# Two-row VectorE outer products over an eight-slot product ring, with the row double-buffering and load groups resized to match

A Trainium2 kernel in raw Bass, reviewed for correctness before it was run.

## The reference

~~~python
import numpy as np
import jax
import jax.numpy as jnp
def _softmax(x, axis=-1):
    return jax.nn.softmax(x, axis=axis)
def _gelu(x):
    return jax.nn.gelu(x, approximate=True)
def _silu(x):
    return jax.nn.silu(x)
def _sigmoid(x):
    return jax.nn.sigmoid(x)
def _layernorm(x, axis=-1, eps=1e-05):
    m = jnp.mean(x, axis=axis, keepdims=True)
    v = jnp.var(x, axis=axis, keepdims=True)
    return (x - m) / jnp.sqrt(v + eps)
def _scatter_add(tgt, idx, src, axis=0):
    return tgt.at[idx].add(src)
def _segment_sum(src, seg, n):
    return jax.ops.segment_sum(src, seg, n)
kernel_name = 'mk_dlrm_tower_d1_rec_r8_2c91ea'
def setup_inputs(seed: int=0):
    np.random.seed(seed)
    _w = jnp.asarray
    def _rec_inputs():
        import jax
        import jax.numpy as jnp
        _tk = jax.random.key(seed)
        dense_ctx = jax.random.normal(jax.random.fold_in(_tk, 190), (1024, 16), jnp.float32)
        ids = jnp.stack([jax.random.randint(jax.random.fold_in(_tk, 200 + f), (1024,), 0, v, jnp.int32) for f, v in enumerate([1250, 125000, 1000, 125000, 1000, 12500, 1250, 1000, 1000, 125000, 1000, 1000, 1250, 125000, 1000, 12500, 125000, 1000, 1250, 125000, 12500, 1000, 1250, 12500, 12500, 125000, 1000, 1000, 1000, 1250, 12500, 12500])], axis=1)
        tbl_0 = 0.05 * jax.random.normal(jax.random.fold_in(_tk, 500 + 0), (1250, 16), jnp.float32)
        tbl_1 = 0.05 * jax.random.normal(jax.random.fold_in(_tk, 500 + 1), (125000, 16), jnp.float32)
        tbl_2 = 0.05 * jax.random.normal(jax.random.fold_in(_tk, 500 + 2), (1000, 16), jnp.float32)
        tbl_3 = 0.05 * jax.random.normal(jax.random.fold_in(_tk, 500 + 3), (125000, 16), jnp.float32)
        tbl_4 = 0.05 * jax.random.normal(jax.random.fold_in(_tk, 500 + 4), (1000, 16), jnp.float32)
        tbl_5 = 0.05 * jax.random.normal(jax.random.fold_in(_tk, 500 + 5), (12500, 16), jnp.float32)
        tbl_6 = 0.05 * jax.random.normal(jax.random.fold_in(_tk, 500 + 6), (1250, 16), jnp.float32)
        tbl_7 = 0.05 * jax.random.normal(jax.random.fold_in(_tk, 500 + 7), (1000, 16), jnp.float32)
        tbl_8 = 0.05 * jax.random.normal(jax.random.fold_in(_tk, 500 + 8), (1000, 16), jnp.float32)
        tbl_9 = 0.05 * jax.random.normal(jax.random.fold_in(_tk, 500 + 9), (125000, 16), jnp.float32)
        tbl_10 = 0.05 * jax.random.normal(jax.random.fold_in(_tk, 500 + 10), (1000, 16), jnp.float32)
        tbl_11 = 0.05 * jax.random.normal(jax.random.fold_in(_tk, 500 + 11), (1000, 16), jnp.float32)
        tbl_12 = 0.05 * jax.random.normal(jax.random.fold_in(_tk, 500 + 12), (1250, 16), jnp.float32)
        tbl_13 = 0.05 * jax.random.normal(jax.random.fold_in(_tk, 500 + 13), (125000, 16), jnp.float32)
        tbl_14 = 0.05 * jax.random.normal(jax.random.fold_in(_tk, 500 + 14), (1000, 16), jnp.float32)
        tbl_15 = 0.05 * jax.random.normal(jax.random.fold_in(_tk, 500 + 15), (12500, 16), jnp.float32)
        tbl_16 = 0.05 * jax.random.normal(jax.random.fold_in(_tk, 500 + 16), (125000, 16), jnp.float32)
        tbl_17 = 0.05 * jax.random.normal(jax.random.fold_in(_tk, 500 + 17), (1000, 16), jnp.float32)
        tbl_18 = 0.05 * jax.random.normal(jax.random.fold_in(_tk, 500 + 18), (1250, 16), jnp.float32)
        tbl_19 = 0.05 * jax.random.normal(jax.random.fold_in(_tk, 500 + 19), (125000, 16), jnp.float32)
        tbl_20 = 0.05 * jax.random.normal(jax.random.fold_in(_tk, 500 + 20), (12500, 16), jnp.float32)
        tbl_21 = 0.05 * jax.random.normal(jax.random.fold_in(_tk, 500 + 21), (1000, 16), jnp.float32)
        tbl_22 = 0.05 * jax.random.normal(jax.random.fold_in(_tk, 500 + 22), (1250, 16), jnp.float32)
        tbl_23 = 0.05 * jax.random.normal(jax.random.fold_in(_tk, 500 + 23), (12500, 16), jnp.float32)
        tbl_24 = 0.05 * jax.random.normal(jax.random.fold_in(_tk, 500 + 24), (12500, 16), jnp.float32)
        tbl_25 = 0.05 * jax.random.normal(jax.random.fold_in(_tk, 500 + 25), (125000, 16), jnp.float32)
        tbl_26 = 0.05 * jax.random.normal(jax.random.fold_in(_tk, 500 + 26), (1000, 16), jnp.float32)
        tbl_27 = 0.05 * jax.random.normal(jax.random.fold_in(_tk, 500 + 27), (1000, 16), jnp.float32)
        tbl_28 = 0.05 * jax.random.normal(jax.random.fold_in(_tk, 500 + 28), (1000, 16), jnp.float32)
        tbl_29 = 0.05 * jax.random.normal(jax.random.fold_in(_tk, 500 + 29), (1250, 16), jnp.float32)
        tbl_30 = 0.05 * jax.random.normal(jax.random.fold_in(_tk, 500 + 30), (12500, 16), jnp.float32)
        tbl_31 = 0.05 * jax.random.normal(jax.random.fold_in(_tk, 500 + 31), (12500, 16), jnp.float32)
        _rk = jax.random.fold_in(_tk, 7)
        W_top1 = 0.0693375 * jax.random.normal(jax.random.fold_in(_tk, 801), (208, 512), jnp.float32)
        W_top2 = 0.0441942 * jax.random.normal(jax.random.fold_in(_tk, 802), (512, 256), jnp.float32)
        W_top3 = 0.0625 * jax.random.normal(jax.random.fold_in(_tk, 803), (256, 1), jnp.float32)
        b_top1 = jnp.zeros((512,), jnp.float32)
        b_top2 = jnp.zeros((256,), jnp.float32)
        return (dense_ctx, ids, tbl_0, tbl_1, tbl_2, tbl_3, tbl_4, tbl_5, tbl_6, tbl_7, tbl_8, tbl_9, tbl_10, tbl_11, tbl_12, tbl_13, tbl_14, tbl_15, tbl_16, tbl_17, tbl_18, tbl_19, tbl_20, tbl_21, tbl_22, tbl_23, tbl_24, tbl_25, tbl_26, tbl_27, tbl_28, tbl_29, tbl_30, tbl_31, W_top1, b_top1, W_top2, b_top2, W_top3)
    dense_ctx, ids, tbl_0, tbl_1, tbl_2, tbl_3, tbl_4, tbl_5, tbl_6, tbl_7, tbl_8, tbl_9, tbl_10, tbl_11, tbl_12, tbl_13, tbl_14, tbl_15, tbl_16, tbl_17, tbl_18, tbl_19, tbl_20, tbl_21, tbl_22, tbl_23, tbl_24, tbl_25, tbl_26, tbl_27, tbl_28, tbl_29, tbl_30, tbl_31, W_top1, b_top1, W_top2, b_top2, W_top3 = _rec_inputs()
    def _L0_rec_setup():
        import jax, jax.numpy as jnp
        import numpy as np
        B, M, D = (2048, 32, 16)
        LAYERS = [64, 64, 64]
        key = jax.random.key(seed)
        ks = jax.random.split(key, 4)
        inp = {'embeddings': jax.random.normal(ks[0], (B, M, D), dtype=jnp.float32)}
        hk_1 = M
        for i, hk in enumerate(LAYERS):
            scale = (2.0 / (M * hk_1 + hk)) ** 0.5
            inp[f'W{i}'] = jax.random.normal(ks[i + 1], (M, hk_1, hk), dtype=jnp.float32) * scale
            hk_1 = hk
        return inp
    _L0_rec_all = _L0_rec_setup()
    _L0_rec_in = {k: v for k, v in _L0_rec_all.items() if k in ('W0', 'W1', 'W2')}
    del _L0_rec_all
    return {'dense_ctx': dense_ctx, 'ids': ids, 'tbl_0': tbl_0, 'tbl_1': tbl_1, 'tbl_2': tbl_2, 'tbl_3': tbl_3, 'tbl_4': tbl_4, 'tbl_5': tbl_5, 'tbl_6': tbl_6, 'tbl_7': tbl_7, 'tbl_8': tbl_8, 'tbl_9': tbl_9, 'tbl_10': tbl_10, 'tbl_11': tbl_11, 'tbl_12': tbl_12, 'tbl_13': tbl_13, 'tbl_14': tbl_14, 'tbl_15': tbl_15, 'tbl_16': tbl_16, 'tbl_17': tbl_17, 'tbl_18': tbl_18, 'tbl_19': tbl_19, 'tbl_20': tbl_20, 'tbl_21': tbl_21, 'tbl_22': tbl_22, 'tbl_23': tbl_23, 'tbl_24': tbl_24, 'tbl_25': tbl_25, 'tbl_26': tbl_26, 'tbl_27': tbl_27, 'tbl_28': tbl_28, 'tbl_29': tbl_29, 'tbl_30': tbl_30, 'tbl_31': tbl_31, 'W_top1': W_top1, 'b_top1': b_top1, 'W_top2': W_top2, 'b_top2': b_top2, 'W_top3': W_top3, 'L0_rec_W0': _L0_rec_in['W0'], 'L0_rec_W1': _L0_rec_in['W1'], 'L0_rec_W2': _L0_rec_in['W2']}
def reference(dense_ctx, ids, tbl_0, tbl_1, tbl_2, tbl_3, tbl_4, tbl_5, tbl_6, tbl_7, tbl_8, tbl_9, tbl_10, tbl_11, tbl_12, tbl_13, tbl_14, tbl_15, tbl_16, tbl_17, tbl_18, tbl_19, tbl_20, tbl_21, tbl_22, tbl_23, tbl_24, tbl_25, tbl_26, tbl_27, tbl_28, tbl_29, tbl_30, tbl_31, W_top1, b_top1, W_top2, b_top2, W_top3, L0_rec_W0, L0_rec_W1, L0_rec_W2):
    import jax
    import jax.numpy as jnp
    def _L0_rec_ref(embeddings, W0, W1, W2):
        import jax, jax.numpy as jnp
        import numpy as np
        B, M, D = (2048, 32, 16)
        LAYERS = [64, 64, 64]
        x0 = embeddings
        xk = x0
        outs = []
        for W in (W0, W1, W2):
            xk = jax.nn.relu(jnp.einsum('bmd,bhd,mhk->bkd', x0, xk, W))
            outs.append(jnp.sum(xk, axis=2))
        return jnp.concatenate(outs, axis=1)
    e = jnp.stack([tbl_0[ids[:, 0]], tbl_1[ids[:, 1]], tbl_2[ids[:, 2]], tbl_3[ids[:, 3]], tbl_4[ids[:, 4]], tbl_5[ids[:, 5]], tbl_6[ids[:, 6]], tbl_7[ids[:, 7]], tbl_8[ids[:, 8]], tbl_9[ids[:, 9]], tbl_10[ids[:, 10]], tbl_11[ids[:, 11]], tbl_12[ids[:, 12]], tbl_13[ids[:, 13]], tbl_14[ids[:, 14]], tbl_15[ids[:, 15]], tbl_16[ids[:, 16]], tbl_17[ids[:, 17]], tbl_18[ids[:, 18]], tbl_19[ids[:, 19]], tbl_20[ids[:, 20]], tbl_21[ids[:, 21]], tbl_22[ids[:, 22]], tbl_23[ids[:, 23]], tbl_24[ids[:, 24]], tbl_25[ids[:, 25]], tbl_26[ids[:, 26]], tbl_27[ids[:, 27]], tbl_28[ids[:, 28]], tbl_29[ids[:, 29]], tbl_30[ids[:, 30]], tbl_31[ids[:, 31]]], axis=1)
    z = _L0_rec_ref(e, L0_rec_W0, L0_rec_W1, L0_rec_W2)
    z = z.reshape(z.shape[0], -1)
    h = jnp.concatenate([z, dense_ctx], axis=1)
    h = jnp.maximum(h @ W_top1 + b_top1, 0.0)
    h = jnp.maximum(h @ W_top2 + b_top2, 0.0)
    y = h @ W_top3
    return y
_drawn_inputs = setup_inputs
def setup_inputs(seed=0):
    import zlib
    import numpy as np
    out = dict(_drawn_inputs(seed))
    spreads = {'b_top1': (0.0, 2.0), 'b_top2': (0.0, 0.8)}
    factors = {'tbl_0': 8.0,
     'tbl_1': 8.0,
     'tbl_2': 8.0,
     'tbl_3': 8.0,
     'tbl_4': 8.0,
     'tbl_5': 8.0,
     'tbl_6': 8.0,
     'tbl_7': 8.0,
     'tbl_8': 8.0,
     'tbl_9': 8.0,
     'tbl_10': 8.0,
     'tbl_11': 8.0,
     'tbl_12': 8.0,
     'tbl_13': 8.0,
     'tbl_14': 8.0,
     'tbl_15': 8.0,
     'tbl_16': 8.0,
     'tbl_17': 8.0,
     'tbl_18': 8.0,
     'tbl_19': 8.0,
     'tbl_20': 8.0,
     'tbl_21': 8.0,
     'tbl_22': 8.0,
     'tbl_23': 8.0,
     'tbl_24': 8.0,
     'tbl_25': 8.0,
     'tbl_26': 8.0,
     'tbl_27': 8.0,
     'tbl_28': 8.0,
     'tbl_29': 8.0,
     'tbl_30': 8.0,
     'tbl_31': 8.0,
     'L0_rec_W0': 3.688,
     'L0_rec_W1': 8.0,
     'L0_rec_W2': 8.0,
     'dense_ctx': 7.483}
    for name, (base, spread) in spreads.items():
        noise = np.random.default_rng([zlib.crc32(name.encode()), seed]).standard_normal(out[name].shape)
        drawn = base * np.exp(spread * noise) if base else spread * noise
        out[name] = jnp.asarray(drawn.astype(out[name].dtype))
    for name, factor in factors.items():
        out[name] = (out[name] * factor).astype(out[name].dtype)
    return out
~~~

## The kernel before

This version passed the check below.

~~~python
import concourse.bass as bass
from concourse import mybir
from contextlib import ExitStack
def cin_tower_kernel(nc, dense_ctx, ids, tables, w_top1, b_top1, w_top2, b_top2, w_top3,
                     w_cin0, w_cin1, w_cin2, y_out):
    fp32, bf16, i32 = mybir.dt.float32, mybir.dt.bfloat16, mybir.dt.int32
    ALU, ACT = mybir.AluOpType, mybir.ActivationFunctionType
    P = 128
    BATCH, FIELDS = ids.shape
    EMB = tables[0].shape[1]
    HID = w_cin1.shape[2]
    CTX = dense_ctx.shape[1]
    TOP1, TOP2 = w_top1.shape[1], w_top2.shape[1]
    BT = P
    TILES = BATCH // BT
    PAR = 2
    HALF = 512
    N = 2 * HALF
    DQ = HALF // BT
    ND = N // BT
    PARTS = 3
    SK = PARTS * FIELDS
    ROWS = FIELDS * HID // P
    ROTS = 5
    RQ = P // FIELDS
    NROT = ROTS * RQ
    SYM = FIELDS - NROT
    DOUBLE = 12
    GROUPS = [(0, 4), (4, 4), (8, 4), (12, 2), (14, 2)]
    AHEAD = 4
    N0, C0 = ROWS - AHEAD, ROWS
    STEPS = 2 * ROWS
    RING = 4
    JOBS = [[] for _ in range(STEPS)]
    JOBS[C0 + 1].append(("stack", 0, 2))
    JOBS[C0 + 3].append(("field", 0, 2))
    ROT_AT = (C0 + 4, C0 + 7, C0 + 10, C0 + 13, STEPS)
    for k, at in enumerate(ROT_AT):
        JOBS[at % STEPS].append(("rot", k, 2 - at // STEPS))
    SUM0 = [[] for _ in range(STEPS)]
    SUM0_AT = (C0 + 6, C0 + 9, C0 + 12, C0 + 15, STEPS + 3)
    for k, at in enumerate(SUM0_AT):
        SUM0[at % STEPS].append((k, 2 - at // STEPS))
    PROLOGUE = [("stack", 0, 0), ("field", 0, 0)] + [("rot", k, 0) for k in range(ROTS)]
    SHARED = PROLOGUE[0:2]
    LATER = [("stack", 0, 1), ("field", 0, 1)]
    FIRST_JOBS = [[job for job in found if job[2] == 2] for found in JOBS]
    FIRST_SUM0 = [[(k, up) for k, up in found if up == 2] for found in SUM0]
    for k in range(ROTS):
        FIRST_JOBS[k].append(("rot", k, 1))
        FIRST_SUM0[2 + k].append((k, 1))
    EARLY = 24
    TOWER_AT = {6: 0, 9: 1, 12: 2, 15: 3}
    PERIODS = TILES * PAR
    def jobs_of(p, s):
        found = FIRST_JOBS[s] if p == 0 else JOBS[s]
        return [(kind, k, up) for kind, k, up in found if p is None or p + up < PERIODS]
    def sums_of(p, s):
        found = FIRST_SUM0[s] if p == 0 else SUM0[s]
        return [(k, up) for k, up in found if p is None or p + up < PERIODS]
    NUMBER = {}
    for kind, k, p in PROLOGUE + LATER:
        NUMBER[kind, k, p] = len(NUMBER)
    for p in range(PERIODS):
        for s in range(STEPS):
            for kind, k, up in jobs_of(p, s):
                NUMBER[kind, k, p + up] = len(NUMBER)
    PER_PERIOD = sum(len(x) for x in JOBS)
    def job_no(kind, k, p):
        return NUMBER[kind, k, p] if isinstance(p, int) else NUMBER[kind, k, 4] + (p - 4) * PER_PERIOD
    def job_buffer(kind, k, par, p):
        return job_no(kind, k, p if isinstance(p, int) else 4 + par) % 2
    def step_no(p, s, last=False):
        return p * STEPS + AHEAD + s - (AHEAD if last and s >= C0 else 0)
    def slot(par, t):
        return par * DOUBLE + t if t < DOUBLE else DOUBLE + t
    def gathered(n):
        return (n * FIELDS - EARLY) * 16
    def wait_for(eng, sem, value):
        if isinstance(value, int) and value <= 0:
            return
        eng.wait_ge(sem, value)
    with ExitStack() as ctx:
        def sb(name, shape, dt=fp32):
            return ctx.enter_context(nc.sbuf_tensor(name, shape, dt))
        def sem(name):
            return ctx.enter_context(nc.semaphore(name))
        w0 = sb("w0", [P, ROTS, HID])
        w1 = sb("w1", [P, ROWS, HID])
        w2 = sb("w2", [P, ROWS, HID])
        t1a = sb("t1a", [P, TOP1])
        t1b = sb("t1b", [HID + CTX, TOP1])
        t2 = sb("t2", [P, TOP1 // P, TOP2])
        t3 = sb("t3", [P, TOP2 // P])
        b1 = sb("b1", [P, TOP1 // P])
        b2 = sb("b2", [P, TOP2 // P])
        ident = sb("ident", [P, P])
        ident_h = sb("ident_h", [P, P], bf16)
        fold = sb("fold", [SK, FIELDS])
        unit = sb("unit", [SK, 2 * FIELDS], bf16)
        sel_rot = sb("sel_rot", [SK, ROTS, P], bf16)
        row_col = sb("row_col", [FIELDS, 2, HID])
        idx = sb("idx", [P, FIELDS], i32)
        emb = sb("emb", [P, FIELDS * EMB])
        zero = sb("zero", [P, 1])
        parts = sb("parts", [P, PARTS, FIELDS * EMB], bf16)
        dense = sb("dense", [P, CTX])
        stack = [sb(f"stack{n}", [SK, N], bf16) for n in range(2)]
        x3_field = sb("x3_field", [HID + FIELDS, N])
        x3, field = x3_field[0:HID, :], x3_field[HID:HID + FIELDS, :]
        rows = sb("rows", [P, DOUBLE + ROWS, N])
        squares = sb("squares", [P, ROTS, N])
        prod = sb("prod", [P, RING, N])
        x1 = [sb(f"x1{n}", [P, N]) for n in "ab"]
        x2 = sb("x2", [P, N])
        tmp = sb("tmp", [P, HALF + HALF // 2])
        rest = tmp[:, 0:FIELDS * EMB]
        half_sum = sb("half_sum", [P, 3, BT])
        za = sb("za", [P, BT])
        zb = sb("zb", [HID + CTX, BT])
        h1 = sb("h1", [P, TOP1 // P, BT])
        w0_mirror = h1[:, :, :].rearrange("p m b -> p (m b)")[:, 0:ROTS * HID].rearrange("p (t k) -> p t k", k=HID)
        h2 = sb("h2", [P, TOP2 // P, BT])
        yv = sb("yv", [1, BT])
        spread = [ctx.enter_context(nc.psum_tensor(f"spread{i}", [P, N], fp32)) for i in range(2)]
        acc0 = ctx.enter_context(nc.psum_tensor("acc0", [P, HALF], fp32))
        acc1 = [ctx.enter_context(nc.psum_tensor(f"acc1{n}", [P, HALF], fp32)) for n in "ab"]
        acc2 = ctx.enter_context(nc.psum_tensor("acc2", [P, HALF], fp32))
        tower = acc0
        w0_wide = nc.dram_tensor("w0_wide", [FIELDS, 2 * FIELDS, HID], fp32, kind="Internal").ap()
        w0_tall = nc.dram_tensor("w0_tall", [2 * FIELDS, FIELDS, HID], fp32, kind="Internal").ap()
        field_dram = nc.dram_tensor("field_dram", [2, FIELDS, N], fp32, kind="Internal").ap()
        s_wide = sem("s_wide")
        s_w0 = sem("s_w0")
        s_w12 = sem("s_w12")
        s_top = sem("s_top")
        s_idx = sem("s_idx")
        s_dense = sem("s_dense")
        s_ident0 = sem("s_ident0")
        s_ident = sem("s_ident")
        s_const = sem("s_const")
        s_sel = sem("s_sel")
        s_w0sum = sem("s_w0sum")
        s_early = sem("s_early")
        s_gather = sem("s_gather")
        s_first_split = sem("s_first_split")
        s_split = sem("s_split")
        s_add = [sem(f"s_add{n}") for n in range(1, 4)]
        s_parts = sem("s_parts")
        s_spread = sem("s_spread")
        s_copied = sem("s_copied")
        s_taken = sem("s_taken")
        s_prod = sem("s_prod")
        s_field = sem("s_field")
        s_rows = [sem(f"s_rows{g}") for g in range(len(GROUPS))]
        s_first = [sem(f"s_first{t}") for t in range(GROUPS[0][1])]
        s_sum0 = sem("s_sum0")
        s_w0loads = sem("s_w0loads")
        s_used = sem("s_used")
        s_x1 = sem("s_x1")
        s_x2 = sem("s_x2")
        s_x3 = sem("s_x3")
        s_sum1 = sem("s_sum1")
        s_sum2 = sem("s_sum2")
        s_sum3 = sem("s_sum3")
        s_last = sem("s_last")
        s_tower = sem("s_tower")
        s_act = sem("s_act")
        s_y = sem("s_y")
        block = ctx.enter_context(nc.Block())
        @block.sync
        def _(sp):
            def load_tile(i):
                if not (isinstance(i, int) and i == 0):
                    sp.wait_ge(s_gather, gathered(i))
                sp.dma_start(idx[:, :], ids[bass.ts(i, BT), :]).then_inc(s_idx, 16)
            def load_dense(i):
                sp.dma_start(dense[:, :], dense_ctx[bass.ts(i, BT), :]).then_inc(s_dense, 16)
            def store(i):
                sp.wait_ge(s_act, (i + 1) * 4)
                sp.dma_start(y_out[bass.ts(i, BT), :].rearrange("b o -> o b"), yv[:, :]).then_inc(s_y, 16)
                sp.wait_ge(s_y, (i + 1) * 16)
            def field_out(p, par):
                sp.wait_ge(s_copied, job_no("field", 0, p) + 1)
                if isinstance(p, int) and p == 0:
                    sp.wait_ge(s_taken, 2)
                sp.dma_start(field_dram[par, :, :], field[:, :]).then_inc(s_field, 16)
                sp.wait_ge(s_field, (p + 1) * 16)
            def spread_rows(par, t, count, done):
                for c in range(2):
                    src = bass.AP(field_dram.tensor, (par * FIELDS + 2 * t + c) * N,
                                  [[0, HID], [2 * N, count], [1, N]])
                    sp.dma_start(rows[c * HID:(c + 1) * HID, slot(par, t):slot(par, t) + count, :], src).then_inc(done, 16)
            def rows_in(p, par, groups):
                for g in groups:
                    t, count = GROUPS[g]
                    if t >= DOUBLE and not (isinstance(p, int) and p == 0):
                        sp.wait_ge(s_prod, step_no(p - 1, C0 + t + count - 1) + 1)
                    spread_rows(par, t, count, s_rows[g])
            load_tile(0)
            sp.dma_start(prod[0:FIELDS, 0:2, :].rearrange("a x y -> a (x y)"),
                         w_cin0.rearrange("a b k -> a (b k)")).then_inc(s_w0loads, 16)
            sp.dma_start(prod[0:FIELDS, 2:4, :].rearrange("b x y -> b (x y)").rearrange("b (a k) -> b a k", k=HID),
                         w_cin0.rearrange("a b k -> b a k")).then_inc(s_w0loads, 16)
            for c in range(2):
                sp.dma_start(w0_wide[:, c * FIELDS:(c + 1) * FIELDS, :], w_cin0).then_inc(s_wide, 16)
                sp.dma_start(w0_tall[c * FIELDS:(c + 1) * FIELDS, :, :], w_cin0).then_inc(s_wide, 16)
            load_dense(0)
            sp.dma_start(w1[:, :, :], w_cin1.rearrange("m h k -> (m h) k").rearrange("(t p) k -> p t k", p=P)).then_inc(s_w12, 16)
            sp.dma_start(w2[:, :, :], w_cin2.rearrange("m h k -> (m h) k").rearrange("(t p) k -> p t k", p=P)).then_inc(s_w12, 16)
            sp.wait_ge(s_wide, 64)
            for q in range(RQ):
                at = slice(q * FIELDS, (q + 1) * FIELDS)
                sp.dma_start(w0[at, :, :], bass.AP(w0_wide.tensor, q * HID, [
                    [(2 * FIELDS + 1) * HID, FIELDS], [RQ * HID, ROTS], [1, HID]])).then_inc(s_w0, 16)
                sp.dma_start(w0_mirror[at, :, :], bass.AP(w0_tall.tensor, q * FIELDS * HID, [
                    [(FIELDS + 1) * HID, FIELDS], [RQ * FIELDS * HID, ROTS], [1, HID]])).then_inc(s_w0, 16)
            sp.dma_start(t1a[:, :], w_top1[0:P, :]).then_inc(s_top, 16)
            sp.dma_start(t1b[:, :], w_top1[P:, :]).then_inc(s_top, 16)
            sp.dma_start(t2[:, :, :], w_top2.rearrange("(t p) n -> p t n", p=P)).then_inc(s_top, 16)
            sp.dma_start(t3[:, :], w_top3.rearrange("(t p) o -> p (t o)", p=P),
                         allow_slow_non_contiguous=True).then_inc(s_top, 16)
            sp.dma_start(b1[:, :], b_top1.rearrange("(t p) -> p t", p=P),
                         allow_slow_non_contiguous=True).then_inc(s_top, 16)
            sp.dma_start(b2[:, :], b_top2.rearrange("(t p) -> p t", p=P),
                         allow_slow_non_contiguous=True).then_inc(s_top, 16)
            load_tile(1)
            field_out(0, 0)
            for t in range(GROUPS[0][1]):
                spread_rows(0, t, 1, s_first[t])
            rows_in(0, 0, (1, 2, 3, 4))
            field_out(1, 1)
            rows_in(1, 1, (0, 1, 2))
            def ahead(p, par, last=False, tile=None):
                if not last:
                    field_out(p + 2, par)
                    rows_in(p + 2, par, (0,))
                rows_in(p + 1, 1 - par, (3, 4))
                if tile is not None:
                    load_tile(tile)
                if not last:
                    rows_in(p + 2, par, (1, 2))
            def turn(i, ids_too=True, first=False, last=False):
                ahead(i * PAR, 0, last)
                if not first:
                    store(i - 1)
                    load_dense(i)
                if not last:
                    ahead(i * PAR + 1, 1, tile=i + 3 if ids_too else None)
            load_tile(2)
            turn(0, first=True)
            with sp.Fori(1, TILES - 3) as i:
                turn(i)
            turn(TILES - 3, ids_too=False)
            turn(TILES - 2, ids_too=False)
            turn(TILES - 1, ids_too=False, last=True)
            store(TILES - 1)
        @block.gpsimd
        def _(pool):
            nc.gpsimd.memset(zero[:, :], 0.0).then_inc(s_ident0, 1)
            zeros = zero[:, :].to_broadcast([P, FIELDS * EMB])
            nc.gpsimd.memset(ident[:, :], 0.0).then_inc(s_ident0, 1)
            pool.wait_ge(s_ident0, 2)
            nc.gpsimd.affine_select(out=ident[:, :], in_=ident[:, :], compare_op=ALU.not_equal, fill=1.0,
                                    base=0, pattern=[[-1, P]], channel_multiplier=1).then_inc(s_ident, 1)
            def gather(i, fields):
                pool.drain()
                for f in fields:
                    pool.indirect_dma_start(
                        out=emb[:, f * EMB:(f + 1) * EMB], out_offset=None, in_=tables[f],
                        in_offset=bass.IndirectOffsetOnAxis(ap=idx[:, f:f + 1], axis=0)
                    ).then_inc(s_early if isinstance(i, int) and i == 0 and f < EARLY else s_gather, 16)
            def split(i):
                pool.drain()
                pool.wait_ge(s_gather, gathered(i + 1))
                pool.wait_ge(s_spread, job_no("stack", 0, (i - 1) * PAR + 1) + 1)
                nc.gpsimd.tensor_tensor(parts[:, 0, :], emb[:, :], zeros, ALU.add).then_inc(s_split, 1)
                pool.wait_ge(s_split, (i - 1) * 3 + 1)
                nc.gpsimd.tensor_tensor(rest[:, :], emb[:, :], parts[:, 0, :], ALU.subtract).then_inc(s_split, 1)
                pool.wait_ge(s_split, (i - 1) * 3 + 2)
                nc.gpsimd.tensor_tensor(parts[:, 1, :], rest[:, :], zeros, ALU.add).then_inc(s_split, 1)
                pool.wait_ge(s_split, (i - 1) * 3 + 3)
                nc.gpsimd.tensor_tensor(parts[:, 2, :], rest[:, :], parts[:, 1, :], ALU.subtract).then_inc(s_parts, 1)
            def sum_d(x, lo, layer, i, par, out, done):
                r = slice(lo, lo + HID)
                q = HALF // 2
                add, base = s_add[layer], i * 5 + 2 * par
                t = tmp
                nc.gpsimd.tensor_tensor(t[r, 0:HALF], x[r, 0:HALF], x[r, HALF:N], ALU.add).then_inc(add, 1)
                pool.wait_ge(add, base + 1)
                nc.gpsimd.tensor_tensor(t[r, HALF:HALF + q], t[r, 0:q], t[r, q:HALF], ALU.add).then_inc(add, 1)
                pool.wait_ge(add, base + 2)
                a, b = t[r, HALF:HALF + BT], t[r, HALF + BT:HALF + q]
                if par == 0:
                    nc.gpsimd.tensor_tensor(half_sum[r, layer, :], a, b, ALU.add).then_inc(done, 1)
                else:
                    nc.gpsimd.tensor_tensor(t[r, 0:BT], a, b, ALU.add).then_inc(add, 1)
                    pool.wait_ge(add, base + 3)
                    nc.gpsimd.tensor_tensor(out, t[r, 0:BT], half_sum[r, layer, :], ALU.add).then_inc(done, 1)
            def sum1(i, par, *also):
                pool.drain()
                for sem_, value in also:
                    pool.wait_ge(sem_, value)
                pool.wait_ge(s_x1, i * PAR + par + 1)
                sum_d(x1[par], 0, 0, i, par, za[0:HID, :], s_sum1)
            def sum2(i, par, *also):
                pool.drain()
                for sem_, value in also:
                    pool.wait_ge(sem_, value)
                pool.wait_ge(s_x2, i * PAR + par + 1)
                sum_d(x2, HID, 1, i, par, za[HID:P, :], s_sum2)
            def sum3(i, par, *also):
                pool.drain()
                for sem_, value in also:
                    pool.wait_ge(sem_, value)
                pool.wait_ge(s_x3, i * PAR + par + 1)
                sum_d(x3, 0, 2, i, par, zb[0:HID, :], s_sum3)
            def turn(i, more=True, last=False):
                sum3(i - 1, 1)
                if not last:
                    split(i + 1)
                sum1(i, 0)
                rest_of_turn(i, more)
            def rest_of_turn(i, more=True):
                if more:
                    sum2(i, 0, (s_idx, (i + 3) * 16))
                    gather(i + 2, range(0, FIELDS // 2))
                else:
                    sum2(i, 0)
                sum3(i, 0)
                sum1(i, 1)
                if more:
                    gather(i + 2, range(FIELDS // 2, FIELDS))
                sum2(i, 1)
            pool.wait_ge(s_idx, 16)
            gather(0, range(FIELDS))
            pool.wait_ge(s_idx, 32)
            pool.wait_ge(s_parts, 1)
            gather(1, range(FIELDS))
            sum1(0, 0)
            split(1)
            rest_of_turn(0)
            with pool.Fori(1, TILES - 2) as i:
                turn(i)
            turn(TILES - 2, more=False)
            turn(TILES - 1, more=False, last=True)
        @block.vector
        def _(dve):
            dve.wait_ge(s_ident, 1)
            nc.vector.tensor_copy(ident_h[:, :], ident[:, :])
            nc.vector.tensor_tensor(fold[:, :], ident[0:SK, 0:FIELDS], ident[0:SK, FIELDS:2 * FIELDS],
                                    ALU.add).then_inc(s_const, 1)
            dve.wait_ge(s_const, 1)
            for c in range(2):
                nc.vector.tensor_tensor(unit[:, c * FIELDS:(c + 1) * FIELDS], fold[:, :],
                                        ident[0:SK, 2 * FIELDS:3 * FIELDS], ALU.add).then_inc(s_const, 1)
            dve.wait_ge(s_const, 3)
            for j in range(NROT):
                nc.vector.tensor_tensor(sel_rot[:, j // RQ, (j % RQ) * FIELDS:(j % RQ + 1) * FIELDS],
                                        unit[:, 0:FIELDS], unit[:, j:j + FIELDS], ALU.add).then_inc(s_sel, 1)
            dve.wait_ge(s_w0, 2 * RQ * 16)
            for q in range(RQ):
                at = slice(q * FIELDS, (q + 1) * FIELDS)
                ts = [t for t in range(ROTS) if 1 <= t * RQ + q <= SYM]
                span = slice(ts[0], ts[-1] + 1)
                last = nc.vector.tensor_tensor(w0[at, span, :], w0[at, span, :], w0_mirror[at, span, :], ALU.add)
            last.then_inc(s_const, 1)
            dve.wait_ge(s_w0loads, 32)
            for c in range(2):
                nc.vector.tensor_reduce(row_col[:, c, :], prod[0:FIELDS, 2 * c:2 * c + 2, :]
                                        .rearrange("a x y -> a (x y)").rearrange("a (b k) -> a k b", k=HID),
                                        mybir.AxisListType.X, ALU.add).then_inc(s_const, 1)
            dve.wait_ge(s_const, 6)
            nc.vector.tensor_scalar(w0[:, :, :], w0[:, :, :], 0.5, None, ALU.mult).then_inc(s_const, 1)
            nc.vector.tensor_tensor(row_col[:, 0, :], row_col[:, 0, :], row_col[:, 1, :], ALU.add).then_inc(s_const, 1)
            dve.wait_ge(s_const, 8)
            nc.vector.scalar_tensor_tensor(out=w0[0:FIELDS, 0, :], in0=row_col[:, 0, :], scalar=-0.125,
                                           in1=w0[0:FIELDS, 0, :], op0=ALU.mult, op1=ALU.add).then_inc(s_w0sum, 1)
            def outer(p, par, layer, t, n):
                if layer == 1:
                    if isinstance(p, int) and p == 0 and t < GROUPS[0][1]:
                        dve.wait_ge(s_first[t], 32)
                    else:
                        for g, (start, _) in enumerate(GROUPS):
                            if t == start:
                                dve.wait_ge(s_rows[g], (p + 1 if g > 0 else p) * 32)
                if layer == 1 and t == 0:
                    dve.wait_ge(s_x1, p + 1)
                if layer == 2 and t == 0:
                    dve.wait_ge(s_x2, p + 1)
                wait_for(dve, s_used, n - RING + 1)
                nc.vector.tensor_tensor(prod[:, t % RING, :], rows[:, slot(par, t), :],
                                        x1[par][:, :] if layer == 1 else x2[:, :], ALU.mult).then_inc(s_prod, 1)
            def period(i, par, last=False):
                p = i * PAR + par
                for t in range(AHEAD, ROWS):
                    outer(p, par, 1, t, step_no(p, t - AHEAD))
                if not last:
                    for t in range(AHEAD):
                        outer(p + 1, 1 - par, 1, t, step_no(p, N0 + t))
                for t in range(ROWS):
                    outer(p, par, 2, t, step_no(p, C0 + t, last))
            dve.wait_ge(s_early, EARLY * 16)
            for step, cols in enumerate((slice(0, EARLY * EMB), slice(EARLY * EMB, FIELDS * EMB))):
                if step == 1:
                    dve.wait_ge(s_gather, gathered(1))
                left = x2[:, cols]
                nc.vector.tensor_copy(parts[:, 0, cols], emb[:, cols]).then_inc(s_first_split, 1)
                dve.wait_ge(s_first_split, step * 3 + 1)
                nc.vector.tensor_tensor(left, emb[:, cols], parts[:, 0, cols], ALU.subtract).then_inc(s_first_split, 1)
                dve.wait_ge(s_first_split, step * 3 + 2)
                nc.vector.tensor_copy(parts[:, 1, cols], left).then_inc(s_first_split, 1)
                dve.wait_ge(s_first_split, step * 3 + 3)
                last = nc.vector.tensor_tensor(parts[:, 2, cols], left, parts[:, 1, cols], ALU.subtract)
            last.then_inc(s_parts, 1)
            for n, (kind, k, p) in enumerate(SHARED):
                got, cols = spread[n % 2], slice(HALF, N)
                dve.wait_ge(s_spread, n + 1)
                if kind == "stack":
                    done = nc.vector.tensor_copy(stack[p][:, cols], got[0:SK, cols])
                else:
                    done = nc.vector.tensor_copy(field[:, cols], got[0:FIELDS, cols])
                done.then_inc(s_taken, 1)
            for t in range(AHEAD):
                outer(0, 0, 1, t, t)
            period(0, 0)
            period(0, 1)
            with dve.Fori(1, TILES - 1) as i:
                period(i, 0)
                period(i, 1)
            period(TILES - 1, 0)
            period(TILES - 1, 1, last=True)
            last_sum = squares[0:HID, 0, 0:BT]
            dve.wait_ge(s_x3, PERIODS)
            nc.vector.tensor_reduce(last_sum, x3.rearrange("k (d b) -> k b d", b=BT),
                                    mybir.AxisListType.X, ALU.add).then_inc(s_last, 1)
            dve.wait_ge(s_last, 1)
            dve.wait_ge(s_sum3, PERIODS - 1)
            nc.vector.tensor_tensor(zb[0:HID, :], last_sum, half_sum[0:HID, 2, :], ALU.add).then_inc(s_sum3, 1)
        @block.tensor
        def _(pe):
            def job(kind, k, p, par):
                n = job_no(kind, k, p)
                taken = job_no("stack", 0, p) + 1 if kind == "field" else n - 1
                wait_for(pe, s_copied, taken)
                if isinstance(p, int) and (kind, k, p) in PROLOGUE + LATER:
                    wait_for(pe, s_taken, min(taken, len(SHARED)))
                out = spread[job_buffer(kind, k, par, p)]
                if kind == "stack":
                    lhs = parts[:, :, :].rearrange("b s (m d) -> b s m d", d=EMB)
                    for d in range(ND):
                        last = nc.tensor.matmul(out[0:SK, d * BT:(d + 1) * BT], lhs[:, :, :, par * ND + d],
                                                ident_h[:, :], start=True, stop=True)
                else:
                    sel = unit[:, 0:FIELDS] if kind == "field" else sel_rot[:, k, :]
                    m = FIELDS if kind == "field" else P
                    for c in range(2):
                        cols = slice(c * HALF, (c + 1) * HALF)
                        last = nc.tensor.matmul(out[0:m, cols], sel, stack[par][:, cols], start=True, stop=True)
                last.then_inc(s_spread, 1)
            def contract(acc, w, operand, first, last):
                for c in range(2):
                    mm = nc.tensor.matmul(acc[c * HID:(c + 1) * HID, :], w, operand[:, c * HALF:(c + 1) * HALF],
                                          start=first, stop=last)
                return mm
            def layer0(k, p):
                pe.wait_ge(s_copied, job_no("rot", k, p) + 1)
                mm = contract(acc0, w0[:, k, :], squares[:, k, :], k == 0, k == ROTS - 1)
                if k == ROTS - 1:
                    mm.then_inc(s_sum0, 1)
            def outer(w, t, acc, n):
                pe.wait_ge(s_prod, n + 1)
                contract(acc, w[:, t, :], prod[:, t % RING, :], t == 0, t == ROWS - 1).then_inc(s_used, 1)
            def tower_step(i, stage):
                if stage == 0:
                    pe.wait_ge(s_dense, (i + 1) * 16)
                    wait_for(pe, s_x1, min((i + 1) * PAR + 2, PERIODS) if isinstance(i, int) else (i + 1) * PAR + 2)
                    mm = nc.tensor.matmul(tower[0:CTX, 0:BT], dense[:, :], ident[:, :], start=True, stop=True)
                else:
                    pe.wait_ge(s_act, i * 4 + stage)
                if stage == 1:
                    pe.wait_ge(s_sum1, (i + 1) * PAR)
                    pe.wait_ge(s_sum2, (i + 1) * PAR)
                    pe.wait_ge(s_sum3, (i + 1) * PAR)
                    for m in range(TOP1 // P):
                        cols = slice(m * P, (m + 1) * P)
                        nc.tensor.matmul(tower[:, cols], t1a[:, cols], za[:, :], start=True, stop=False)
                        mm = nc.tensor.matmul(tower[:, cols], t1b[:, cols], zb[:, :], start=False, stop=True)
                if stage == 2:
                    for m in range(TOP2 // P):
                        cols = slice(m * P, (m + 1) * P)
                        for k in range(TOP1 // P):
                            mm = nc.tensor.matmul(tower[:, cols], t2[:, k, cols], h1[:, k, :],
                                                  start=(k == 0), stop=(k == TOP1 // P - 1))
                if stage == 3:
                    for k in range(TOP2 // P):
                        mm = nc.tensor.matmul(tower[0:1, 0:BT], t3[:, k:k + 1], h2[:, k, :],
                                              start=(k == 0), stop=(k == TOP2 // P - 1))
                mm.then_inc(s_tower, 1)
            def period(i, par, first=False, last=False):
                p = i * PAR + par
                for s in range(STEPS):
                    if s < N0:
                        outer(w1, s + AHEAD, acc1[par], step_no(p, s))
                    elif s < C0:
                        if s == N0:
                            wait_for(pe, s_x2, p)
                        if not last:
                            outer(w1, s - N0, acc1[1 - par], step_no(p, s))
                    else:
                        if s == C0:
                            wait_for(pe, s_x3, p)
                        outer(w2, s - C0, acc2, step_no(p, s, last))
                    for kind, k, up in jobs_of(p if isinstance(p, int) else None, s):
                        if kind == "stack" and par == 0 and up == PAR:
                            pe.wait_ge(s_parts, i + 2)
                        job(kind, k, p + up, (par + up) % 2)
                    for k, up in sums_of(p if isinstance(p, int) else None, s):
                        if k == 0:
                            pe.wait_ge(s_x1, p + up)
                            if par == 0 and not first:
                                pe.wait_ge(s_act, i * 4)
                        layer0(k, p + up)
                    if par == 0 and not first and s in TOWER_AT:
                        tower_step(i - 1, TOWER_AT[s])
            pe.wait_ge(s_sel, NROT)
            pe.wait_ge(s_parts, 1)
            for kind, k, p in PROLOGUE:
                job(kind, k, p, p)
                if kind == "rot" and k == 2:
                    pe.wait_ge(s_w0sum, 1)
                if kind == "rot" and k >= 2:
                    layer0(k - 2, 0)
            for k in range(ROTS - 2, ROTS):
                layer0(k, 0)
            for kind, k, p in LATER:
                job(kind, k, p, p)
            pe.wait_ge(s_w12, 32)
            pe.wait_ge(s_top, 6 * 16)
            for t in range(AHEAD):
                outer(w1, t, acc1[0], t)
            period(0, 0, first=True)
            period(0, 1)
            with pe.Fori(1, TILES - 1) as i:
                period(i, 0)
                period(i, 1)
            period(TILES - 1, 0)
            period(TILES - 1, 1, last=True)
            for stage in range(4):
                tower_step(TILES - 1, stage)
        @block.scalar
        def _(act):
            def job(kind, k, p, par):
                n = job_no(kind, k, p)
                got = spread[job_buffer(kind, k, par, p)]
                act.wait_ge(s_spread, n + 1)
                cols = slice(0, HALF if isinstance(p, int) and (kind, k, p) in SHARED else N)
                if kind == "stack":
                    done = nc.scalar.activation(stack[par][:, cols], got[0:SK, cols], ACT.Copy)
                elif kind == "field":
                    if not (isinstance(p, int) and p == 0):
                        act.wait_ge(s_field, p * 16)
                    done = nc.scalar.activation(field[:, cols], got[0:FIELDS, cols], ACT.Copy)
                else:
                    wait_for(act, s_sum0, p)
                    done = nc.scalar.activation(squares[:, k, cols], got[:, cols], ACT.Square)
                done.then_inc(s_copied, 1)
            def relu_twice(x, acc, done):
                for c in range(2):
                    for h in range(2):
                        last = nc.scalar.activation(x[h * HID:(h + 1) * HID, c * HALF:(c + 1) * HALF],
                                                    acc[c * HID:(c + 1) * HID, :], ACT.Relu)
                last.then_inc(done, 1)
            def relu1(p, par):
                act.wait_ge(s_sum0, p + 1)
                if not (isinstance(p, int) and p < 2):
                    act.wait_ge(s_prod, step_no(p - 2, N0 - 1) + 1)
                    act.wait_ge(s_sum1, p - 1)
                relu_twice(x1[par], acc0, s_x1)
            def relu2(p, par):
                act.wait_ge(s_used, step_no(p, N0 - 1) + 1)
                if not (isinstance(p, int) and p == 0):
                    act.wait_ge(s_prod, step_no(p - 1, STEPS - 1) + 1)
                    act.wait_ge(s_sum2, p)
                relu_twice(x2, acc1[par], s_x2)
            def relu3(p, last=False):
                act.wait_ge(s_used, step_no(p, STEPS - 1, last) + 1)
                if not (isinstance(p, int) and p == 0):
                    act.wait_ge(s_sum3, p)
                for c in range(2):
                    done = nc.scalar.activation(x3[:, c * HALF:(c + 1) * HALF], acc2[c * HID:(c + 1) * HID, :], ACT.Relu)
                done.then_inc(s_x3, 1)
            def tower_step(i, stage):
                act.wait_ge(s_tower, i * 4 + stage + 1)
                if stage == 0:
                    done = nc.scalar.activation(zb[HID:HID + CTX, :], tower[0:CTX, 0:BT], ACT.Copy)
                if stage == 1:
                    for m in range(TOP1 // P):
                        done = nc.scalar.activation(h1[:, m, :], tower[:, m * P:(m + 1) * P], ACT.Relu, bias=b1[:, m:m + 1])
                if stage == 2:
                    for m in range(TOP2 // P):
                        done = nc.scalar.activation(h2[:, m, :], tower[:, m * P:(m + 1) * P], ACT.Relu, bias=b2[:, m:m + 1])
                if stage == 3:
                    done = nc.scalar.activation(yv[:, :], tower[0:1, 0:BT], ACT.Copy)
                done.then_inc(s_act, 1)
            def period(i, par, first=False, last=False):
                p = i * PAR + par
                for s in range(STEPS):
                    if s == 0 and not first:
                        relu3(p - 1)
                    if s == N0 - 1:
                        relu2(p, par)
                    for kind, k, up in jobs_of(p if isinstance(p, int) else None, s):
                        job(kind, k, p + up, (par + up) % 2)
                    for k, up in sums_of(p if isinstance(p, int) else None, s):
                        if k == ROTS - 1:
                            relu1(p + up, (par + up) % 2)
                    if par == 0 and not first and s in TOWER_AT:
                        tower_step(i - 1, TOWER_AT[s])
            for kind, k, p in PROLOGUE:
                job(kind, k, p, p)
            relu1(0, 0)
            for kind, k, p in LATER:
                job(kind, k, p, p)
            act.wait_ge(s_top, 6 * 16)
            period(0, 0, first=True)
            period(0, 1)
            with act.Fori(1, TILES - 1) as i:
                period(i, 0)
                period(i, 1)
            period(TILES - 1, 0)
            period(TILES - 1, 1, last=True)
            relu3(TILES * PAR - 1, last=True)
            for stage in range(4):
                tower_step(TILES - 1, stage)
def kernel(**inputs):
    import numpy as np
    import concourse.bacc as bacc
    from concourse.bass_utils import run_bass_kernel_spmd
    nc = bacc.Bacc("TRN2", target_bir_lowering=False, num_devices=1)
    arrays, aps = {}, {}
    for name, value in inputs.items():
        a = np.ascontiguousarray(value)
        arrays[f"in_{name}"] = a
        aps[name] = nc.dram_tensor(f"in_{name}", a.shape, mybir.dt.from_np(a.dtype), kind="ExternalInput").ap()
    batch, fields = inputs["ids"].shape
    y = nc.dram_tensor("out_y", (batch, 1), mybir.dt.float32, kind="ExternalOutput").ap()
    cin_tower_kernel(nc, aps["dense_ctx"], aps["ids"], [aps[f"tbl_{f}"] for f in range(fields)],
                     aps["W_top1"], aps["b_top1"], aps["W_top2"], aps["b_top2"], aps["W_top3"],
                     aps["L0_rec_W0"], aps["L0_rec_W1"], aps["L0_rec_W2"], y)
    return run_bass_kernel_spmd(nc, [arrays], core_ids=[0]).results[0]["out_y"]
~~~

## The change

Each VectorE multiply in CIN layers 1 and 2 now handles two row blocks at once. It reads `rows[:, slot:slot+PAIR, :]` against `x` broadcast over the pair, which halves the instruction count and its fixed overhead. The product ring grows from 4 to 8 slots so that a pair can be produced while earlier pairs are consumed. The space comes from `rows`, where only the first 8 row blocks stay double-buffered and the other 8 are reloaded in groups of two. `s_prod` rises by `PAIR` per instruction, so every existing step count keeps its meaning.

~~~diff
--- before.py
+++ after.py
@@ -24,14 +24,15 @@
     ROTS = 5
     RQ = P // FIELDS
     NROT = ROTS * RQ
     SYM = FIELDS - NROT
-    DOUBLE = 12
-    GROUPS = [(0, 4), (4, 4), (8, 4), (12, 2), (14, 2)]
+    DOUBLE = 8
+    GROUPS = [(0, 4), (4, 4), (8, 2), (10, 2), (12, 2), (14, 2)]
     AHEAD = 4
     N0, C0 = ROWS - AHEAD, ROWS
     STEPS = 2 * ROWS
-    RING = 4
+    PAIR = 2
+    RING = 8
     JOBS = [[] for _ in range(STEPS)]
     JOBS[C0 + 1].append(("stack", 0, 2))
     JOBS[C0 + 3].append(("field", 0, 2))
     ROT_AT = (C0 + 4, C0 + 7, C0 + 10, C0 + 13, STEPS)
@@ -71,8 +72,10 @@
     def job_buffer(kind, k, par, p):
         return job_no(kind, k, p if isinstance(p, int) else 4 + par) % 2
     def step_no(p, s, last=False):
         return p * STEPS + AHEAD + s - (AHEAD if last and s >= C0 else 0)
+    def buffer(s, last=False):
+        return step_no(0, s, last) % RING
     def slot(par, t):
         return par * DOUBLE + t if t < DOUBLE else DOUBLE + t
     def gathered(n):
         return (n * FIELDS - EARLY) * 16
@@ -227,20 +230,20 @@
             load_tile(1)
             field_out(0, 0)
             for t in range(GROUPS[0][1]):
                 spread_rows(0, t, 1, s_first[t])
-            rows_in(0, 0, (1, 2, 3, 4))
+            rows_in(0, 0, (1, 2, 3, 4, 5))
             field_out(1, 1)
-            rows_in(1, 1, (0, 1, 2))
+            rows_in(1, 1, (0, 1))
             def ahead(p, par, last=False, tile=None):
                 if not last:
                     field_out(p + 2, par)
                     rows_in(p + 2, par, (0,))
-                rows_in(p + 1, 1 - par, (3, 4))
+                rows_in(p + 1, 1 - par, (2, 3, 4, 5))
                 if tile is not None:
                     load_tile(tile)
                 if not last:
-                    rows_in(p + 2, par, (1, 2))
+                    rows_in(p + 2, par, (1,))
             def turn(i, ids_too=True, first=False, last=False):
                 ahead(i * PAR, 0, last)
                 if not first:
                     store(i - 1)
@@ -375,32 +378,35 @@
             nc.vector.tensor_tensor(row_col[:, 0, :], row_col[:, 0, :], row_col[:, 1, :], ALU.add).then_inc(s_const, 1)
             dve.wait_ge(s_const, 8)
             nc.vector.scalar_tensor_tensor(out=w0[0:FIELDS, 0, :], in0=row_col[:, 0, :], scalar=-0.125,
                                            in1=w0[0:FIELDS, 0, :], op0=ALU.mult, op1=ALU.add).then_inc(s_w0sum, 1)
-            def outer(p, par, layer, t, n):
+            def outer(p, par, layer, t, n, at):
                 if layer == 1:
                     if isinstance(p, int) and p == 0 and t < GROUPS[0][1]:
-                        dve.wait_ge(s_first[t], 32)
+                        for row in range(t, t + PAIR):
+                            dve.wait_ge(s_first[row], 32)
                     else:
                         for g, (start, _) in enumerate(GROUPS):
                             if t == start:
                                 dve.wait_ge(s_rows[g], (p + 1 if g > 0 else p) * 32)
                 if layer == 1 and t == 0:
                     dve.wait_ge(s_x1, p + 1)
                 if layer == 2 and t == 0:
                     dve.wait_ge(s_x2, p + 1)
-                wait_for(dve, s_used, n - RING + 1)
-                nc.vector.tensor_tensor(prod[:, t % RING, :], rows[:, slot(par, t), :],
-                                        x1[par][:, :] if layer == 1 else x2[:, :], ALU.mult).then_inc(s_prod, 1)
+                wait_for(dve, s_used, n + PAIR - RING)
+                x = x1[par] if layer == 1 else x2
+                nc.vector.tensor_tensor(prod[:, at:at + PAIR, :], rows[:, slot(par, t):slot(par, t) + PAIR, :],
+                                        x[:, :].unsqueeze(1).to_broadcast([P, PAIR, N]),
+                                        ALU.mult).then_inc(s_prod, PAIR)
             def period(i, par, last=False):
                 p = i * PAR + par
-                for t in range(AHEAD, ROWS):
-                    outer(p, par, 1, t, step_no(p, t - AHEAD))
+                for t in range(AHEAD, ROWS, PAIR):
+                    outer(p, par, 1, t, step_no(p, t - AHEAD), buffer(t - AHEAD))
                 if not last:
-                    for t in range(AHEAD):
-                        outer(p + 1, 1 - par, 1, t, step_no(p, N0 + t))
-                for t in range(ROWS):
-                    outer(p, par, 2, t, step_no(p, C0 + t, last))
+                    for t in range(0, AHEAD, PAIR):
+                        outer(p + 1, 1 - par, 1, t, step_no(p, N0 + t), buffer(N0 + t))
+                for t in range(0, ROWS, PAIR):
+                    outer(p, par, 2, t, step_no(p, C0 + t, last), buffer(C0 + t, last))
             dve.wait_ge(s_early, EARLY * 16)
             for step, cols in enumerate((slice(0, EARLY * EMB), slice(EARLY * EMB, FIELDS * EMB))):
                 if step == 1:
                     dve.wait_ge(s_gather, gathered(1))
@@ -420,10 +426,10 @@
                     done = nc.vector.tensor_copy(stack[p][:, cols], got[0:SK, cols])
                 else:
                     done = nc.vector.tensor_copy(field[:, cols], got[0:FIELDS, cols])
                 done.then_inc(s_taken, 1)
-            for t in range(AHEAD):
-                outer(0, 0, 1, t, t)
+            for t in range(0, AHEAD, PAIR):
+                outer(0, 0, 1, t, t, t)
             period(0, 0)
             period(0, 1)
             with dve.Fori(1, TILES - 1) as i:
                 period(i, 0)
@@ -467,11 +473,12 @@
                 pe.wait_ge(s_copied, job_no("rot", k, p) + 1)
                 mm = contract(acc0, w0[:, k, :], squares[:, k, :], k == 0, k == ROTS - 1)
                 if k == ROTS - 1:
                     mm.then_inc(s_sum0, 1)
-            def outer(w, t, acc, n):
-                pe.wait_ge(s_prod, n + 1)
-                contract(acc, w[:, t, :], prod[:, t % RING, :], t == 0, t == ROWS - 1).then_inc(s_used, 1)
+            def outer(w, t, acc, n, at):
+                if t % PAIR == 0:
+                    pe.wait_ge(s_prod, n + PAIR)
+                contract(acc, w[:, t, :], prod[:, at, :], t == 0, t == ROWS - 1).then_inc(s_used, 1)
             def tower_step(i, stage):
                 if stage == 0:
                     pe.wait_ge(s_dense, (i + 1) * 16)
                     wait_for(pe, s_x1, min((i + 1) * PAR + 2, PERIODS) if isinstance(i, int) else (i + 1) * PAR + 2)
@@ -500,18 +507,18 @@
             def period(i, par, first=False, last=False):
                 p = i * PAR + par
                 for s in range(STEPS):
                     if s < N0:
-                        outer(w1, s + AHEAD, acc1[par], step_no(p, s))
+                        outer(w1, s + AHEAD, acc1[par], step_no(p, s), buffer(s))
                     elif s < C0:
                         if s == N0:
                             wait_for(pe, s_x2, p)
                         if not last:
-                            outer(w1, s - N0, acc1[1 - par], step_no(p, s))
+                            outer(w1, s - N0, acc1[1 - par], step_no(p, s), buffer(s))
                     else:
                         if s == C0:
                             wait_for(pe, s_x3, p)
-                        outer(w2, s - C0, acc2, step_no(p, s, last))
+                        outer(w2, s - C0, acc2, step_no(p, s, last), buffer(s, last))
                     for kind, k, up in jobs_of(p if isinstance(p, int) else None, s):
                         if kind == "stack" and par == 0 and up == PAR:
                             pe.wait_ge(s_parts, i + 2)
                         job(kind, k, p + up, (par + up) % 2)
@@ -537,9 +544,9 @@
                 job(kind, k, p, p)
             pe.wait_ge(s_w12, 32)
             pe.wait_ge(s_top, 6 * 16)
             for t in range(AHEAD):
-                outer(w1, t, acc1[0], t)
+                outer(w1, t, acc1[0], t, t)
             period(0, 0, first=True)
             period(0, 1)
             with pe.Fori(1, TILES - 1) as i:
                 period(i, 0)
~~~

## The check

The check is the build for the chip, then a run in the instruction-level simulator with its race detector on. The run must end, and the outputs must be finite and agree with the reference within bounds. The ways it can end:

A. it passes
B. a data race: two accesses to the same memory (SBUF, PSUM or DRAM) that nothing orders, a PSUM bank conflict among them
C. a semaphore race: a wait that different increments can meet, or an increment or clear that is not ordered with a wait and can change what the wait sees
D. deadlock or hang: instructions wait on each other for ever, whether the build finds the cycle, the simulator stops, or the run times out
E. NaN or inf turns up in an output or on the way
F. wrong values: finite, but they differ from the reference by more than the check allows
G. a read of memory that was never written or still holds another tile's data, or an access out of bounds
H. the build refuses the kernel: no space, an operand or instruction that the hardware rules do not allow, or a check of the builder such as low-precision accumulation
I. the chip stops the program with an error

## The review, before the run

Constants: FIELDS=32, HID=64, ROWS=16, N=1024, AHEAD=4, N0=12, C0=16, STEPS=32, TILES=8, PERIODS=16.

**`prod` ring (VectorE writes, TensorE reads).** Steps n and n+1 overwrite the slots of n-8 and n-7, so `s_used` must reach n-6. `wait_for(dve, s_used, n + PAIR - RING)` asks exactly that.
- TensorE waits at even t for `n + PAIR`, which covers both rows. Every pair starts at an even t on both engines.
- `buffer(s)` drops p because 32p mod 8 = 0. It gives 4 at s=0, 0 at s=12 and 4 at s=16, always even, so `at:at + PAIR` never passes slot 7.
- In the last period the four look-ahead steps vanish. Layer 1 ends at n=32p+15, and layer 2 starts at n=32p+16 in slot 0. Both engines pass `last`.
- The prologue uses slots 0 to 3, then `buffer(0)` = 4. The W0 staging reads of `prod` precede the first product in VectorE order, behind `s_const`.

**`s_prod` thresholds.** The count moves in twos, so an odd threshold would be met late.
- `relu1` waits for 32(p-2)+16.
- `relu2` waits for 32(p-1)+36.
- `rows_in` waits for 32(p-1)+20+t+count.
- TensorE waits for n+2 with n even.

All are even, and those of `relu1` and `relu2` name the same finished work as before.

**`rows` slots.** `slot` gives 0–7 for par 0, 8–15 for par 1 and 16–23 for t≥8, which is 24 = DOUBLE+ROWS. No pair straddles a boundary.
- Groups 2–5 (single copy) are refilled only after `sp.wait_ge(s_prod, ...)` shows that layer 2 of the previous period has read them.
- Group 0 for p+2 follows `field_out(p + 2, par)`. That needs the field job at TensorE step 19, whose pair wait at t=2 covers rows 0–3 of layer 2.
- Group 1 for p+2 is issued after the group 5 wait, when all of layer 2 of p has been read.

**`s_rows` counts.** Each group load adds 32. Group 0 is loaded for p=1..15 and waited at p·32; period 0 uses `s_first`, and both rows of a pair are now waited. Groups 1–5 are loaded for p=0..15 and waited at (p+1)·32. Starts 0, 4, 8, 10, 12 and 14 are all even, so `t == start` is never skipped. Two periods of group 1 share a semaphore, as before and with the same issue order. Groups 2–5 cannot have two periods in flight.

**`field_dram`.** `field_out(p+2)` follows products of layer 2 of p, by which time VectorE has waited on every group of p. All reads of that half have landed.

**Deadlock.** Group g≥2 of p+1 waits for layer 2 of p, which needs only loads already issued. VectorE still has t=4..7 of p+1 preloaded. Both rows of a pair have the same x and row-group dependencies, apart from rows 0–3 of period 0, whose loads wait on no product, so the coarser wait adds no cycle. The larger ring only relaxes back-pressure.

**Space and operands.** `rows` shrinks from 28 to 24 blocks and `prod` grows from 4 to 8, so SBUF use is unchanged. The multiply uses two free dimensions, with a step-0 middle dimension on one input. Both SBUF inputs start at partition 0. PSUM use is untouched, and the change takes one extra semaphore.

**Numerics.** The products, accumulation order and dtypes are the same. TensorE reads no slot before VectorE writes it.

**Least trusted place:** `.then_inc(s_prod, PAIR)`. The overview page of the Trainium skill gives compute semaphores an increment of 1, and this is the only compute instruction here that adds 2. If the builder allows only unit increments, the failure comes at build time. The `.unsqueeze(1).to_broadcast(...)` form is also new in this file, but it describes an ordinary access pattern. Neither looks like a likely refusal, and the increment is consistent with every wait.

Chances: A 0.80, B 0.04, C 0.03, D 0.03, E 0.01, F 0.02, G 0.01, H 0.05, I 0.01.

Forecast: A

## The result

The version passed the check.

## Why

The pass fits the counts. No run with a part left out is shown, so each slip below is worked from the code and marked not run.

**Product ring.** A pair at step n writes the slots last used by steps n-8 and n-7. `wait_for(dve, s_used, n + PAIR - RING)` asks for n-6, so TensorE has finished steps up to n-7. The old form `n - RING + 1` with RING=8 would ask for n-7. That frees only step n-8, and the pair's second row could land on a slot still being read (not run).

**Slot choice.** The old index `t % RING` was right for four slots because AHEAD is also 4. In period p, the look-ahead rows t=0..3 have n=32p+16..19, and layer 2 starts at n=32p+20. With eight slots, `t % RING` would send both runs to slots 0–3 only four steps apart, while the wait covers steps eight and seven back. That would be a race (not run). `buffer` takes the slot from the step count instead. It gives 0–3 for the look-ahead and 4 for the start of layer 2. Dropping p is allowed because 32 is a multiple of 8. The last period has no look-ahead, and both engines pass `last`, so layer 2 starts at slot 0 on both.

**Counts of `s_prod`.** `.then_inc(s_prod, PAIR)` keeps one count per row, so the older thresholds still name the same work. TensorE waits at even t for `n + PAIR`. The waits in `relu1` (32(p-2)+16), `relu2` (32(p-1)+36) and `rows_in` (32(p-1)+20+t+count) are all even. If the instruction added only 1, the seven pairs n=0 to 12 would leave `s_prod` at 7. In code order, VectorE's pair n=14 needs `s_used` at 8, and TensorE's earlier step n=6 needs `s_prod` at 8. TensorE would have used six steps, so neither could go on (not run).

**Row slots.** `slot` yields 0–7, 8–15 and 16–23 of 24 blocks, and every pair starts on an even t inside one range.
- Groups 2–5 exist once. The condition `t >= DOUBLE` makes them wait on `s_prod` for the last read of the period before.
- Group 0 of p+2 follows `field_out(p + 2, par)`. TensorE reaches that field job after step 19, having waited for the pair t=2,3, so rows 0–3 have been read.
- Group 1 of p+2 has no wait of its own. It is safe because SyncE issues it after the group 5 wait, which covers all of layer 2 of p. Issued together with group 0, it could overwrite rows 4–7 too early (not run).

**Row waits.** The starts 0, 4, 8, 10, 12 and 14 are even, so the loop in steps of two meets each `t == start`. For rows 0–3 of the first period both halves of a pair wait through `for row in range(t, t + PAIR)`. Waiting for `s_first[t]` alone would leave the second row unordered (not run).

**Space and values.** `rows` loses four blocks and `prod` gains four. The products and the accumulation order do not change.

One pass shows that the build accepted the increment of 2 and the broadcast operand. It says nothing about speed.

## On a chip

Group 1 of p+2 can be in flight on `s_rows[1]` before VectorE has waited for group 1 of p+1. The DMA page of the Trainium skill reports that a later DMA's early increments can meet such a wait while the earlier load is unfinished. Here SyncE issues `field_out(p + 2, par)` between the two loads and waits for its full `s_field` count. By that page's account an engine's increment lands after that engine's earlier writes, so this orders the earlier load on the engines that both DMAs use. The earlier kernel had the same pattern for its groups 1 and 2. The skill's overview page also gives compute semaphores an increment of 1, so the increment of 2 on a chip rests on nothing shown.

## The review in hindsight

The forecast was right. The deciding step was the ring count: "Steps n and n+1 overwrite the slots of n-8 and n-7, so `s_used` must reach n-6", followed by the check that `buffer` gives even slots and the same ones on both engines. The parity check on every `s_prod` threshold closed another new risk.

One place was passed over too lightly: "Two periods of group 1 share a semaphore, as before and with the same issue order." That rests on the older version having passed and does not show that the first load has landed. The code offers a reason that the review did not use: between the loads of p+1 and p+2, SyncE waits for the full `s_field` count of `field_out(p + 2, par)`, whose increments land after the earlier load's writes on the engines they share. The later claim that all reads of a `field_dram` half "have landed" leans on the same wait. The check raised no fault there.

The least trusted place, `.then_inc(s_prod, PAIR)`, was a fair choice given the overview page. The build and the simulator accepted it.

## What to carry to other kernels

When a ring grows, recompute the slot from the running step count and check it across every place where the loop index restarts, because an index that was right modulo 4 can be wrong modulo 8. When one instruction begins to cover several rows, recheck the free-slot wait, the size of the increment, the alignment of every threshold and the waits for each row it reads. Where loads of two periods share a semaphore, count whether both can be in flight at the wait, since the DMA page warns that increments from the later one can fill the count.
